# Reordering the first slot's Vector and Tensor work: weight maximum, output scales, first image's planes and the second image's sum

A Trainium2 kernel in raw Bass, reviewed for correctness before it was run.

## The reference

~~~python
import numpy as np
import jax
import jax.numpy as jnp
def _softmax(x, axis=-1):
    return jax.nn.softmax(x, axis=axis)
def _gelu(x):
    return jax.nn.gelu(x, approximate=True)
def _silu(x):
    return jax.nn.silu(x)
def _sigmoid(x):
    return jax.nn.sigmoid(x)
def _layernorm(x, axis=-1, eps=1e-05):
    m = jnp.mean(x, axis=axis, keepdims=True)
    v = jnp.var(x, axis=axis, keepdims=True)
    return (x - m) / jnp.sqrt(v + eps)
def _scatter_add(tgt, idx, src, axis=0):
    return tgt.at[idx].add(src)
def _segment_sum(src, seg, n):
    return jax.ops.segment_sum(src, seg, n)
kernel_name = 'mk_conv_preact_d1_conv_nchw256_r2_d849b3'
def setup_inputs(seed: int=0):
    np.random.seed(seed)
    _w = jnp.asarray
    def _rec_inputs():
        import jax
        import jax.numpy as jnp
        _gk = jax.random.key(seed)
        x = -0.0002091 + 1 * jax.random.normal(jax.random.fold_in(_gk, 1), (32, 128, 56, 56), jnp.float32)
        return x
    x = _rec_inputs()
    def _L0_conv_setup():
        import jax, jax.numpy as jnp
        import numpy as np
        THRESHOLD = 0.05
        def _quantize(weight, Wp, Wn):
            max_val = jnp.max(jnp.abs(weight))
            safe_max = jnp.where(max_val > 0, max_val, jnp.ones_like(max_val))
            w_norm = jnp.where(max_val > 0, weight / safe_max, weight)
            delta = THRESHOLD * jnp.max(jnp.abs(w_norm))
            tern = jnp.where(w_norm > delta, 1.0, jnp.where(w_norm < -delta, -1.0, 0.0)).astype(weight.dtype)
            wq = jnp.where(tern > 0, Wp[0] * tern, jnp.where(tern < 0, Wn[0] * tern, tern))
            return wq
        key = jax.random.key(seed)
        k1, k2, k3 = jax.random.split(key, 3)
        x = jax.random.normal(k1, (32, 128, 56, 56), dtype=jnp.float32)
        weight = jax.random.normal(k2, (128, 128, 3, 3), dtype=jnp.float32) * 0.05
        bias = jax.random.normal(k3, (128,), dtype=jnp.float32) * 0.01
        Wp = jnp.ones((1,), dtype=jnp.float32)
        Wn = jnp.ones((1,), dtype=jnp.float32)
        return {'x': x, 'weight': weight, 'bias': bias, 'Wp': Wp, 'Wn': Wn}
    _L0_conv_all = _L0_conv_setup()
    _L0_conv_in = {k: v for k, v in _L0_conv_all.items() if k in ('weight', 'bias', 'Wp', 'Wn')}
    del _L0_conv_all
    return {'x': x, 'L0_conv_weight': _L0_conv_in['weight'], 'L0_conv_bias': _L0_conv_in['bias'], 'L0_conv_Wp': _L0_conv_in['Wp'], 'L0_conv_Wn': _L0_conv_in['Wn']}
def reference(x, L0_conv_weight, L0_conv_bias, L0_conv_Wp, L0_conv_Wn):
    import jax
    import jax.numpy as jnp
    def _L0_conv_ref(x, weight, bias, Wp, Wn):
        import jax, jax.numpy as jnp
        import numpy as np
        THRESHOLD = 0.05
        def _quantize(weight, Wp, Wn):
            max_val = jnp.max(jnp.abs(weight))
            safe_max = jnp.where(max_val > 0, max_val, jnp.ones_like(max_val))
            w_norm = jnp.where(max_val > 0, weight / safe_max, weight)
            delta = THRESHOLD * jnp.max(jnp.abs(w_norm))
            tern = jnp.where(w_norm > delta, 1.0, jnp.where(w_norm < -delta, -1.0, 0.0)).astype(weight.dtype)
            wq = jnp.where(tern > 0, Wp[0] * tern, jnp.where(tern < 0, Wn[0] * tern, tern))
            return wq
        wq = _quantize(weight, Wp, Wn)
        out = jax.lax.conv_general_dilated(x, wq, window_strides=(1, 1), padding=((1, 1), (1, 1)), lhs_dilation=(1, 1), rhs_dilation=(1, 1), dimension_numbers=('NCHW', 'OIHW', 'NCHW'), feature_group_count=1)
        return out + bias[None, :, None, None]
    def _gn(v, G=32, eps=1e-05):
        B_, C_, H_, W_ = v.shape
        g = v.reshape(B_, G, C_ // G, H_, W_)
        m = jnp.mean(g, axis=(2, 3, 4), keepdims=True)
        s = jnp.var(g, axis=(2, 3, 4), keepdims=True)
        return ((g - m) / jnp.sqrt(s + eps)).reshape(v.shape)
    def _ln_c(v, eps=1e-06):
        m = jnp.mean(v, axis=1, keepdims=True)
        s = jnp.var(v, axis=1, keepdims=True)
        return (v - m) / jnp.sqrt(s + eps)
    def _ln_t(v, eps=1e-05):
        m = jnp.mean(v, axis=-1, keepdims=True)
        s = jnp.var(v, axis=-1, keepdims=True)
        return (v - m) / jnp.sqrt(s + eps)
    def _to_tokens(v):
        B_, C_, H_, W_ = v.shape
        return v.reshape(B_, C_, H_ * W_).transpose(0, 2, 1)
    def _from_tokens(t, like):
        B_, C_, H_, W_ = like.shape
        return t.transpose(0, 2, 1).reshape(B_, C_, H_, W_)
    x = x + _L0_conv_ref(_gn(x), L0_conv_weight, L0_conv_bias, L0_conv_Wp, L0_conv_Wn)
    return x
_drawn_inputs = setup_inputs
def setup_inputs(seed=0):
    import zlib
    import numpy as np
    out = dict(_drawn_inputs(seed))
    spreads = {}
    factors = {'L0_conv_bias': 174.019}
    for name, (base, spread) in spreads.items():
        noise = np.random.default_rng([zlib.crc32(name.encode()), seed]).standard_normal(out[name].shape)
        drawn = base * np.exp(spread * noise) if base else spread * noise
        out[name] = jnp.asarray(drawn.astype(out[name].dtype))
    for name, factor in factors.items():
        out[name] = (out[name] * factor).astype(out[name].dtype)
    return out
~~~

## The kernel before

This version passed the check below.

Parts that the change does not touch are left out, as marked.

~~~python
from contextlib import ExitStack
import concourse.bass as bass
from concourse import mybir
P = 128
GROUPS = 32
EPS = 1e-5
THRESHOLD = 0.05
NORM_SCALE = 256.0
VAR_SCALE = (NORM_SCALE / 2) ** -2
X_BUFS = 4
HALVES = 2
C, D, A, B = range(4)
EVEN, ODD = range(2)
BANKS = 4
VAR_COL, MEAN_COL = 510, 511
HI, LO = range(2)
PSUM_BANK = 512
WARM_UP = 6
TURNS = (0.5, -0.5, -1.0)
ALU = mybir.AluOpType
ACT = mybir.ActivationFunctionType
F16 = mybir.dt.float16
F32 = mybir.dt.float32
I32 = mybir.dt.int32
AX_X = mybir.AxisListType.X
def conv_preact_kernel(nc, x, weight, bias, wp, wn, out):
    N_IMG, CH, H, W = x.shape
    TAPS = 3
    PAIRS = W // 2
    ROWS = H // HALVES
    COLS = ROWS * PAIRS
    BANK_ROWS = H // BANKS
    BANK_COLS = BANK_ROWS * PAIRS
    FIRST_ROWS = ROWS + 1
    GROUP_N = CH // GROUPS * H * W
# ... lines 36 to 40 left out
    with ExitStack() as ctx:
        def sb(name, shape, dt=F32):
            return ctx.enter_context(nc.sbuf_tensor(name, shape, dt))
        def sem(name):
            return ctx.enter_context(nc.semaphore(name))
# ... lines 46 to 83 left out
        even_ps = ctx.enter_context(nc.psum_tensor("even_rows", [P, BANKS * PSUM_BANK], F32))
        odd_ps = ctx.enter_context(nc.psum_tensor("odd_rows", [P, BANKS * PSUM_BANK], F32))
        STATS_BANK = (BANKS - 1) * PSUM_BANK
# ... lines 87 to 183 left out
        def _(sp):
            def run(p):
# ... lines 186 to 217 left out
                def load_last_output(img):
                    for of in plane_ready + [edges_ready, sumsq_ready]:
                        sp.wait_ge(of, img.count(plus=1))
                    for h in range(HALVES):
                        sp.dma_start(half_of(x_sb[img.buf], h), in_dram(out_dram, img, h)).then_inc(last_output_loaded, 16)
                def emit(prev, now, nxt, far, third, fourth):
                    if nxt and not now:
                        for img in (nxt, far, third, fourth):
                            if img.buf != nxt.buf or img is nxt:
                                load(img, 0, first=img is nxt)
# ... lines 228 to 238 left out
                    elif prev:
                        store_last(prev)
                    if p and now and nxt and not far:
                        load_last_output(nxt)
                slots(p, sp, emit, ahead=5)
# ... lines 244 to 256 left out
        def _(pool):
# ... lines 258 to 273 left out
            def run(p):
# ... lines 275 to 302 left out
                def add_residual(img, h):
# ... lines 304 to 311 left out
                    pool.dma_start(y, of, accum_op=ALU.add).then_inc(residual_added[img.buf][h], 16)
                def emit(prev, now, nxt, far, third):
                    if now:
                        second_half_b(now, prev)
# ... lines 316 to 327 left out
        def _(act):
# ... lines 329 to 334 left out
            def run(p):
# ... lines 336 to 390 left out
                def root(img):
# ... lines 392 to 394 left out
                                         scale=VAR_SCALE).then_inc(var_ready, 1)
                    nc.scalar.activation(std[:, b], var_ps, ACT.Sqrt, bias=eps_sb[:],
                                         scale=-VAR_SCALE).then_inc(std_ready, 1)
                def emit(prev, now, nxt, far):
                    first_slot, second_slot = not now and not prev, now and not prev
                    if first_slot:
                        take_mean(nxt)
                        sum_squares(nxt)
                        centre(nxt)
                        root(nxt)
                        take_mean(far)
                        edges(nxt)
                        make_first_hi(nxt)
                        make_hi(nxt, D)
                    elif second_slot:
                        sum_squares(nxt)
                        make_hi(now, A)
                        copy_c(now)
                        make_hi(now, B)
                        root(nxt)
                        take_mean(far)
                        copy_d(now)
                        centre(nxt)
                        make_hi(nxt, C)
                        make_hi(nxt, D)
                        sum_squares(far)
                        edges(nxt)
                        make_hi(nxt, A)
                    elif now:
                        if nxt:
                            root(nxt)
                        if far:
                            take_mean(far)
                        if nxt:
                            centre(nxt)
                        make_hi(now, B)
                        copy_c(now)
                        if nxt:
                            make_hi(nxt, C)
                        if far:
                            sum_squares(far)
                        copy_d(now)
                        if nxt:
                            make_hi(nxt, D)
                            edges(nxt)
                            make_hi(nxt, A)
                slots(p, act, emit)
            run(0)
            act.wait_ge(flag_ready, 1)
            with act.If(act.value_load(differ[0:1, 0:1], min_val=0, max_val=1) != 0):
                for h in range(HALVES):
                    act.wait_ge(y_stored[1][h], N_IMG // X_BUFS * 16)
                act.dma_start(w_raw, weight.rearrange("o i h w -> o (i h w)")).then_inc(w_loaded, 16)
                run(1)
        @block.vector
        def _(dve):
            nc.vector.memset(eps_sb[:], EPS * VAR_SCALE).then_inc(zero_ready, 1)
            nc.vector.memset(neg_eps_sb[:], -EPS * VAR_SCALE).then_inc(zero_ready, 1)
            nc.vector.memset(no_bias[:], 0.0).then_inc(zero_ready, 1)
            steps = [0]
            def step(ins):
                steps[0] += 1
                ins.then_inc(w_step, 1)
                dve.wait_ge(w_step, steps[0])
            pos = w_pos[:].rearrange("p c h w -> p (c h w)")
            neg = w_neg[:].rearrange("p c h w -> p (c h w)")
            def local_max():
                dve.wait_ge(w_loaded, 16)
                nc.vector.tensor_reduce(w_absmax[:], w_raw, AX_X, ALU.max,
                                        apply_absolute_value=True).then_inc(w_max_local, 1)
            def ternary_weights():
                dve.wait_ge(w_max_turned, 1)
                step(nc.vector.tensor_reduce(w_max[:], w_max_ps, AX_X, ALU.max))
                nc.vector.tensor_scalar(above[:], w_max[:], THRESHOLD, None, ALU.mult)
                nc.vector.tensor_scalar(below[:], w_max[:], -THRESHOLD, None, ALU.mult).then_inc(w_step, 1)
                steps[0] += 1
                dve.wait_ge(scalars_loaded, 32)
                step(nc.vector.tensor_tensor(equal[:], wp_sb[:], wn_sb[:], ALU.is_equal))
                step(nc.vector.tensor_scalar(neg, w_raw, below[:], equal[:], ALU.is_lt, ALU.mult))
                nc.vector.scalar_tensor_tensor(pos, w_raw, above[:], neg, ALU.is_gt, ALU.subtract).then_inc(w_ternary, 1)
            def negative_weights():
                dve.wait_ge(w_loaded, 32)
                dve.wait_ge(w_ternary, 1)
                nc.vector.tensor_scalar(neg, w_raw, below[:], None, ALU.is_lt).then_inc(w_ternary, 1)
            def output_scales():
                nc.vector.tensor_tensor(differ[:], wp_sb[0:1, :], wn_sb[0:1, :], ALU.not_equal).then_inc(flag_ready, 1)
                nc.vector.tensor_scalar(out_scale[:, 0, 0:1], wp_sb[:], 1.0 / NORM_SCALE, None, ALU.mult)
                nc.vector.tensor_scalar(out_scale[:, 0, 1:2], wp_sb[:], -1.0 / NORM_SCALE, None, ALU.mult)
                nc.vector.tensor_scalar(out_scale[:, 1, 0:1], wn_sb[:], -1.0 / NORM_SCALE, None, ALU.mult)
                nc.vector.tensor_scalar(out_scale[:, 1, 1:2], wn_sb[:], 1.0 / NORM_SCALE, None, ALU.mult).then_inc(scale_ready, 1)
            def run(p):
                def turned_weights(js):
                    for j in js:
                        wait(dve, product_done[j], p * N_IMG * HALVES)
                        dve.wait_ge(w_turned, 4 * p + j + 1)
                        nc.vector.tensor_copy(w_lhsT[:, j].rearrange("p k c -> p (k c)"), turned_ps(j)).then_inc(w_ready, 1)
                def plane_free(img, j):
                    dve.wait_ge(x_loaded[img.buf], img.turn * 32 + 32)
                    wait(dve, lo_ready[j], img.count())
                def make_c(img):
                    dve.wait_ge(x_loaded[img.buf], img.turn * 32 + 32)
                    wait(dve, lo_ready[C], img.count(plus=-1))
                    xs = x_sb[img.buf]
                    nc.vector.scalar_tensor_tensor(plane_of(img, C)[:], columns(xs, EVEN), 1.0, columns(xs, ODD), ALU.mult, ALU.add,
                                                   accum_out=sum_of(img)).then_inc(sum_ready, 1)
                def make_first_c(img, h):
                    if h == 0:
                        dve.wait_ge(half_x_loaded, 16 * (p + 1))
                        wait(dve, lo_ready[C], img.count(plus=-1))
                    else:
                        dve.wait_ge(x_loaded[img.buf], img.turn * 32 + 32)
                    xs, rows = x_sb[img.buf], slice(h * ROWS, (h + 1) * ROWS)
                    ins = nc.vector.scalar_tensor_tensor(plane_of(img, C)[:, rows], columns(xs, EVEN)[:, rows], 1.0, columns(xs, ODD)[:, rows],
                                                         ALU.mult, ALU.add,
                                                         accum_out=sum_of(img) if h else first_sum[:])
                    if h == 0:
                        ins.then_inc(x_loaded[img.buf], 16)
                    else:
                        ins.then_inc(sum_ready, 1)
                def make_first_d(img, h):
                    plane_free(img, D)
                    rows = slice(h * ROWS, (h + 1) * ROWS)
                    ins = nc.vector.tensor_tensor(plane[D][:, rows], columns(x_sb[img.buf], ODD)[:, rows],
                                                  columns(x_sb[img.buf], EVEN)[:, rows], ALU.subtract)
                    if h:
                        ins.then_inc(plane_ready[D], 1)
                def make_d(img):
                    plane_free(img, D)
                    xs = x_sb[img.buf]
                    nc.vector.tensor_tensor(plane[D][:], columns(xs, ODD), columns(xs, EVEN),
                                            ALU.subtract).then_inc(plane_ready[D], 1)
                def make_a(img):
                    plane_free(img, A)
                    odd = columns(x_sb[img.buf], ODD)
                    nc.vector.tensor_tensor(plane[A][:, :, 1:], odd[:, :, 1:], odd[:, :, 0:PAIRS - 1],
                                            ALU.subtract).then_inc(plane_ready[A], 1)
                def first_rstd(img):
                    b = b_slice(img)
                    dve.wait_ge(std_ready, img.count(plus=1))
                    nc.vector.reciprocal(rstd0[:, b], std[:, b]).then_inc(rstd_ready, 1)
                def newton_factor(img):
                    b = b_slice(img)
                    dve.wait_ge(rstd_ready, img.count(plus=1))
                    dve.wait_ge(var_ready, img.count(plus=1))
                    nc.vector.scalar_tensor_tensor(newton[:, b], neg_var[:, b], rstd0[:, b], rstd0[:, b],
                                                   ALU.mult, ALU.mult).then_inc(newton_ready, 1)
                def scale_of_x(img):
                    b = b_slice(img)
                    dve.wait_ge(newton_ready, img.count(plus=1))
                    nc.vector.scalar_tensor_tensor(norm_scale[:, b], newton[:, b], 3.0, rstd0[:, b],
                                                   ALU.add, ALU.mult).then_inc(scale_of_x_ready, 1)
                def rstd_of_x(img):
                    first_rstd(img)
                    newton_factor(img)
                    scale_of_x(img)
                def make_lo(img, j):
                    dve.wait_ge(hi_ready[j], img.count(plus=1))
                    nc.vector.scalar_tensor_tensor(part(img, j, LO), plane_of(img, j)[:], norm_scale[:, b_slice(img)],
                                                   part(img, j, HI), ALU.mult,
                                                   ALU.subtract).then_inc(lo_ready[j], 1)
                def make_first_lo(img):
                    for h, hi, lo in ((0, half_hi_ready, half_lo_ready), (1, hi_ready[C], lo_ready[C])):
                        dve.wait_ge(hi, p + 1 if h == 0 else img.count(plus=1))
                        nc.vector.scalar_tensor_tensor(first_rows(part(img, C, LO), h), first_rows(plane_of(img, C), h),
                                                       norm_scale[:, b_slice(img)], first_rows(part(img, C, HI), h),
                                                       ALU.mult, ALU.subtract).then_inc(lo, 1)
                def output_rows(img, odd):
                    prod, other, ready, done = ((A, d_sb, d_ready, even_done), (B, c_sb, c_ready, odd_done))[odd]
                    dve.wait_ge(product_done[prod], img.half(HALVES - 1, 1, 1))
                    dve.wait_ge(ready, img.count(plus=1))
                    for h in range(HALVES):
                        wait(dve, y_stored[img.buf][h], img.turn * 16)
                    nc.vector.scalar_tensor_tensor(columns_of(y_sb[img.buf], 0, BANKS, odd), product_ps(odd),
                                                   out_scale[:, p, 0:1], other[:], ALU.mult, ALU.add).then_inc(done, 1)
                def add_half_residual(img):
                    dve.wait_ge(x_loaded[img.buf], img.turn * 32 + 32)
                    dve.wait_ge(even_done, img.count(plus=1))
                    dve.wait_ge(odd_done, img.count(plus=1))
                    y, x = [t[img.buf][:, ROWS:2 * ROWS, :] for t in (y_sb, x_sb)]
                    nc.vector.tensor_tensor(y, y, x, ALU.add).then_inc(half_residual_added, 1)
                def add_last_residual(img, h, odd):
                    if p:
                        dve.wait_ge(last_output_loaded, 32)
                    t, ready = ((d_sb, d_ready), (c_sb, c_ready))[odd]
                    dve.wait_ge(ready, img.count(plus=1))
                    b = slice(2 * h, 2 * h + 2)
                    nc.vector.tensor_tensor(t[:, b], t[:, b], columns_of(x_sb[img.buf], 2 * h, 2 * h + 2, odd), ALU.add).then_inc(last_residual, 1)
                def last_output_rows(img, b0, b1, odd, done):
                    prod, other = ((A, d_sb), (B, c_sb))[odd]
                    if b1 % 2:
                        dve.wait_ge(last_bank_done[odd], p + 1)
                    else:
                        dve.wait_ge(product_done[prod], img.half(b1 // 2 - 1, 1, 1))
                    dve.wait_ge(last_residual, 4 * p + 2 * (b0 // 2) + odd + 1)
                    wait(dve, y_stored[img.buf][b0 // 2], img.turn * 16)
                    nc.vector.scalar_tensor_tensor(columns_of(y_sb[img.buf], b0, b1, odd), product_ps(odd, b0, b1), out_scale[:, p, 0:1], other[:, b0:b1],
                                                   ALU.mult, ALU.add).then_inc(done, 1)
                def emit(prev, now, nxt, far, third):
                    first_slot, second_slot = not now and not prev, now and not prev
                    if first_slot:
                        if p == 0:
                            local_max()
                        make_first_c(nxt, 0)
                        make_first_c(nxt, 1)
                        if p == 0:
                            ternary_weights()
                            output_scales()
                        make_c(far)
                        make_first_d(nxt, 0)
                        turned_weights((C, D))
                        rstd_of_x(nxt)
                        make_first_d(nxt, 1)
                        make_first_lo(nxt)
                    elif second_slot:
                        make_a(now)
                        make_lo(now, D)
                        turned_weights((A, B))
                        make_lo(now, A)
                        make_c(far)
                        make_lo(now, B)
                        make_d(nxt)
                        first_rstd(nxt)
                        make_a(nxt)
                        newton_factor(nxt)
                        scale_of_x(nxt)
                        output_rows(now, EVEN)
                        make_lo(nxt, C)
                        make_lo(nxt, D)
                        make_c(third)
                    elif now and nxt:
                        output_rows(prev, ODD)
                        first_rstd(nxt)
                        make_lo(now, A)
                        newton_factor(nxt)
                        make_d(nxt)
                        scale_of_x(nxt)
                        make_lo(now, B)
                        make_lo(nxt, C)
                        make_a(nxt)
                        if third:
                            make_c(third)
                        output_rows(now, EVEN)
                        make_lo(nxt, D)
                    elif now:
                        output_rows(prev, ODD)
                        make_lo(now, A)
                        make_lo(now, B)
                        if p == 0:
                            add_half_residual(prev)
                        for odd in (EVEN, ODD):
                            add_last_residual(now, 0, odd)
                        last_output_rows(now, 0, 2, EVEN, first_rows_done[EVEN])
                        last_output_rows(now, 0, 2, ODD, first_rows_done[ODD])
                        for odd in (EVEN, ODD):
                            add_last_residual(now, 1, odd)
                        last_output_rows(now, 2, 3, EVEN, last_rows_done[EVEN])
                        last_output_rows(now, 2, 3, ODD, last_rows_done[ODD])
                        last_output_rows(now, 3, 4, EVEN, even_done)
                        last_output_rows(now, 3, 4, ODD, odd_done)
                slots(p, dve, emit, ahead=4)
            run(0)
            with dve.If(dve.value_load(differ[0:1, 0:1], min_val=0, max_val=1) != 0):
                negative_weights()
                run(1)
        @block.tensor
        def _(pe):
            def run(p):
                def turn_max():
                    pe.wait_ge(w_max_local, 1)
                    nc.tensor.transpose(w_max_ps, w_absmax[:].broadcast_to([P, P]), ident[:]).then_inc(w_max_turned, 1)
                def turn_weights(of):
                    pe.wait_ge(w_ternary, p + 1)
                    taps = {C: ((0, 0), (1, 0), (2, 0)), D: ((0, 1), (1, 0), (2, 1)), A: ((0, 2),), B: ((2, 2),)}
                    for j in of:
                        for kh in range(TAPS):
                            for n, (kw, t) in enumerate(taps[j]):
                                ins = nc.tensor.matmul(turned_ps(j)[:, kh * P:(kh + 1) * P],
                                                       (w_neg if p else w_pos)[:, :, kh, kw], turn[:, t],
                                                       start=n == 0, stop=n == len(taps[j]) - 1)
                        ins.then_inc(w_turned, 1)
                def warm_up():
                    for _ in range(WARM_UP):
                        nc.tensor.matmul(odd_ps[:, 0:TAPS * P], turn[:, 0],
                                         turn[:].rearrange("p k c -> p (k c)"), start=True, stop=True)
                def sum_first_mean(img):
                    pe.wait_ge(sum_ready, img.count(plus=1))
                    nc.tensor.matmul(mean_ps, group_mean[:], first_sum[:], start=True, stop=False)
                    nc.tensor.matmul(mean_ps, group_mean[:], sum_of(img), start=False,
                                     stop=True).then_inc(mean_summed, 1)
                def sum_stats(img, ahead, start=True):
                    pe.wait_ge(sumsq_ready, img.count(plus=1))
                    if ahead:
                        pe.wait_ge(sum_ready, ahead.count(plus=1))
                        nc.tensor.matmul(stats_ps, group_mean[:], sums[:, img.buf, :], start=start, stop=True,
                                         skip_group_check=not start).then_inc(var_summed, 1)
                    else:
                        nc.tensor.matmul(var_ps, group_mean[:], sums[:, img.buf, 0:1], start=True,
                                         stop=True).then_inc(var_summed, 1)
                def multiply(img, prod, b, done=None):
                    odd = prod in (D, B)
                    for kh, which in ((1, HI), (0, HI), (0, LO), (2, HI), (2, LO), (1, LO)):
                        r0 = max(b * BANK_ROWS, 1 - kh)
                        r1 = min((b + 1) * BANK_ROWS, H + 1 - kh)
                        ins = nc.tensor.matmul(product_ps(odd, b, b + 1)[:, 0, r0 - b * BANK_ROWS:r1 - b * BANK_ROWS, :],
                                               w_lhsT[:, prod, kh, :], part(img, prod, which)[:, r0 + kh - 1:r1 + kh - 1, :],
                                               start=(kh, which) == (1, HI) and prod in (C, D), stop=(kh, which) == (1, LO),
                                               skip_group_check=prod in (A, B))
                    if b % 2:
                        ins.then_inc(product_done[prod], 1)
                    elif done:
                        ins.then_inc(done, 1)
                def emit(prev, now, nxt, far):
                    first_slot, second_slot = not now and not prev, now and not prev
                    if first_slot:
                        wait(pe, odd_done, nxt.count())
                        wait(pe, even_done, nxt.count())
                        if p == 0:
                            turn_max()
                        sum_first_mean(nxt)
                        pe.wait_ge(negmean_ready, nxt.count(plus=1))
                        turn_weights((C, D))
                        sum_stats(nxt, far)
                        turn_weights((A, B))
                        warm_up()
                        pe.wait_ge(std_ready, nxt.count(plus=1))
                        pe.wait_ge(negmean_ready, far.count(plus=1))
                    if second_slot:
                        pe.wait_ge(w_ready, 4 * p + 2)
                    if now:
                        wait(pe, even_done, now.count())
                        if nxt and now.j > 1:
                            sum_stats(nxt, far)
                        if second_slot:
                            pe.wait_ge(half_lo_ready, p + 1)
                        else:
                            pe.wait_ge(lo_ready[C], now.count(plus=1))
                        multiply(now, C, 0)
                        multiply(now, C, 1)
                        if second_slot:
                            pe.wait_ge(lo_ready[C], now.count(plus=1))
                        multiply(now, C, 2)
                        if now.j == 1:
                            sum_stats(nxt, far)
                        if nxt and now.j:
                            pe.wait_ge(std_ready, nxt.count(plus=1))
                        if far and now.j:
                            pe.wait_ge(negmean_ready, far.count(plus=1))
                        multiply(now, C, 3)
                        wait(pe, odd_done, now.count())
                        pe.wait_ge(lo_ready[D], now.count(plus=1))
                        multiply(now, D, 0)
                        multiply(now, D, 1)
                        if second_slot:
                            pe.wait_ge(w_ready, 4 * p + 4)
                        multiply(now, D, 2)
                        multiply(now, D, 3)
                        pe.wait_ge(lo_ready[A], now.count(plus=1))
                        pe.wait_ge(c_ready, now.count(plus=1))
                        multiply(now, A, 0)
                        multiply(now, A, 1)
                        if second_slot:
                            sum_stats(nxt, far, start=False)
                        if nxt:
                            multiply(now, A, 2)
                            if second_slot:
                                pe.wait_ge(std_ready, nxt.count(plus=1))
                                pe.wait_ge(negmean_ready, far.count(plus=1))
                            multiply(now, A, 3)
                        pe.wait_ge(lo_ready[B], now.count(plus=1))
                        pe.wait_ge(d_ready, now.count(plus=1))
                        multiply(now, B, 0)
                        multiply(now, B, 1)
                        if not nxt:
                            multiply(now, A, 2, done=last_bank_done[EVEN])
                        multiply(now, B, 2, done=None if nxt else last_bank_done[ODD])
                        if not nxt:
                            multiply(now, A, 3)
                        multiply(now, B, 3)
                slots(p, pe, emit)
            pe.wait_ge(consts_ready, 2 + len(TURNS))
            run(0)
            pe.wait_ge(flag_ready, 1)
            with pe.If(pe.value_load(differ[0:1, 0:1], min_val=0, max_val=1) != 0):
                run(1)
_INS = ['x', 'L0_conv_weight', 'L0_conv_bias', 'L0_conv_Wp', 'L0_conv_Wn']
def kernel(**inputs):
    import numpy as _np
    import concourse.bacc as _bacc
    from concourse import mybir as _mybir
    from concourse.bass_utils import run_bass_kernel_spmd as _run
    nc = _bacc.Bacc("TRN2", target_bir_lowering=False, num_devices=1)
    arrays, args = {}, []
    for name in _INS:
        a = _np.ascontiguousarray(inputs[name])
        arrays[f"in_{name}_dram"] = a
        args.append(nc.dram_tensor(f"in_{name}_dram", a.shape, _mybir.dt.from_np(a.dtype), kind="ExternalInput").ap())
    shape = inputs['x'].shape
    args.append(nc.dram_tensor("out_0_dram", shape, _mybir.dt.float32, kind="ExternalOutput").ap())
    conv_preact_kernel(nc, *args)
    r = _run(nc, [arrays], core_ids=[0])
    return r.results[0]["out_0_dram"]
~~~

## The change

The change shortens the pipeline's start-up by putting the first image's critical chain ahead of weight preparation. The Vector engine forms the first image's C plane before the weight maximum. It then fills the time while the maximum is transposed with the output scales and the first half of plane D, and moves the second image's C plane to the end of the slot. The Tensor engine sums the first mean before it transposes the weight maximum, so the mean is available earlier.

~~~diff
--- before.py
+++ after.py
@@ -591,21 +591,21 @@
                                                    ALU.mult, ALU.add).then_inc(done, 1)
                 def emit(prev, now, nxt, far, third):
                     first_slot, second_slot = not now and not prev, now and not prev
                     if first_slot:
-                        if p == 0:
-                            local_max()
                         make_first_c(nxt, 0)
                         make_first_c(nxt, 1)
                         if p == 0:
+                            local_max()
+                            output_scales()
+                        make_first_d(nxt, 0)
+                        if p == 0:
                             ternary_weights()
-                            output_scales()
-                        make_c(far)
-                        make_first_d(nxt, 0)
+                        make_first_d(nxt, 1)
                         turned_weights((C, D))
                         rstd_of_x(nxt)
-                        make_first_d(nxt, 1)
                         make_first_lo(nxt)
+                        make_c(far)
                     elif second_slot:
                         make_a(now)
                         make_lo(now, D)
                         turned_weights((A, B))
@@ -707,11 +707,11 @@
                     first_slot, second_slot = not now and not prev, now and not prev
                     if first_slot:
                         wait(pe, odd_done, nxt.count())
                         wait(pe, even_done, nxt.count())
+                        sum_first_mean(nxt)
                         if p == 0:
                             turn_max()
-                        sum_first_mean(nxt)
                         pe.wait_ge(negmean_ready, nxt.count(plus=1))
                         turn_weights((C, D))
                         sum_stats(nxt, far)
                         turn_weights((A, B))
~~~

## The check

The check is the build for the chip, then a run in the instruction-level simulator with its race detector on. The run must end, and the outputs must be finite and agree with the reference within bounds. The ways it can end:

A. it passes
B. a data race: two accesses to the same memory (SBUF, PSUM or DRAM) that nothing orders, a PSUM bank conflict among them
C. a semaphore race: a wait that different increments can meet, or an increment or clear that is not ordered with a wait and can change what the wait sees
D. deadlock or hang: instructions wait on each other for ever, whether the build finds the cycle, the simulator stops, or the run times out
E. NaN or inf turns up in an output or on the way
F. wrong values: finite, but they differ from the reference by more than the check allows
G. a read of memory that was never written or still holds another tile's data, or an access out of bounds
H. the build refuses the kernel: no space, an operand or instruction that the hardware rules do not allow, or a check of the builder such as low-precision accumulation
I. the chip stops the program with an error

## The review, before the run

**Least trusted: `output_scales()` against the loads of `wp_sb` and `wn_sb`.**
- The only Vector wait for these loads is `dve.wait_ge(scalars_loaded, 32)`, inside `ternary_weights()`.
- Before the change, `output_scales()` came after that call and was covered by it. Now it follows `local_max()` and precedes `ternary_weights()`.
- Its first instruction is `tensor_tensor(differ[:], wp_sb[0:1, :], wn_sb[0:1, :], ...)`. Four more instructions then read the same tensors to fill `out_scale`.
- By then the Vector engine has waited on `half_x_loaded`, `x_loaded[0]` and `w_loaded >= 16`. None of these is the semaphore of the scalar DMAs.
- The Trainium skill ("DMA: Bandwidth & Descriptors") says a shared queue or engine does not order DMA writes, and that only the full completion count shows the data has landed. The arrivals of the x and weight loads that it waited for therefore prove nothing about the scalars.
- The tiny loads may well land before image 0, so the values could be right. The DMA write and the Vector read are still unordered, and a happens-before detector reports that at the read.
- The issuing code is among the omitted lines. It would close this gap if an issuer waited for `scalars_loaded` before starting the x or weight load, which is unlikely.

**Second fault, later in the same slot: a cycle through `make_c(far)`.** With p = 0, nxt = image 0 and far = image 1:
1. `sum_stats(nxt, far)` on PE executes `pe.wait_ge(sum_ready, ahead.count(plus=1))`, which needs 2. `make_first_c(nxt, 1)` supplies 1, and the second increment comes from `make_c(far)`.
2. `make_c(far)` now follows `rstd_of_x(nxt)`, whose first wait is `std_ready >= 1`.
3. `std_ready` comes from ACT's `root(nxt)`, which reads `var_ps`. Its wait is not shown, but it must be `var_summed`, which only `sum_stats` increments.
4. `sum_stats` is still waiting for step 1.

DVE waits for ACT, ACT for PE, and PE for DVE. In the old order `make_c(far)` preceded `rstd_of_x`, so the chain was open. If the run gets past the scalar reads, it stops here. The scalar reads execute earlier and depend on none of these three waits, so an online race report comes first.

**Checked and found safe:**
- `local_max()` after `make_first_c`: PE's `sum_first_mean` needs only `sum_ready` at 1, then `turn_max` waits for `w_max_local`. DVE reaches `w_max_turned` after supplying both, so there is no cycle here.
- `sum_first_mean` before `turn_max`: the mean group closes with `stop=True` before the transpose, so no accumulation is interrupted. In the old order PE could already write `mean_ps` while DVE read `w_max_ps`, which suggests that they sit in different banks.
- `turn_weights((C, D))` waits for `w_ternary`, which DVE signals after reading `w_max_ps`. `turned_weights((C, D))` needs `w_turned` at 2, issued before `sum_stats`, so that part still advances.
- Both halves of `make_first_d` keep `plane_free(img, D)`. `plane_ready[D]` is still raised once, after the second half.
- `w_step` counts: `output_scales` never touches `w_step`, so the targets in `ternary_weights` are unchanged.
- `flag_ready` and `scale_ready` are still raised once each.
- Shapes, dtypes, allocation and arithmetic are untouched. The second pass omits `output_scales` but has the same `make_c(far)` cycle.

The two candidates are close. The cycle is close to certain from the visible code. The forecast turns on the detector reporting the earlier unordered read before the simulation stalls.

Chances: A 1%, B 50%, C 1%, D 43%, E 1%, F 1%, G 2%, H 1%, I 0%.

Forecast: B

## The result

The version read memory that it had not written, or went out of bounds.

~~~text
RuntimeError: Attempt to read data for sbuf tensor wn_sb (id: 35) accessed memory that's uninitialized
~~~

## The repair

A later version passed the same check. Against the failing version:

~~~diff
--- before.py
+++ after.py
@@ -471,18 +471,19 @@
                 dve.wait_ge(scalars_loaded, 32)
                 step(nc.vector.tensor_tensor(equal[:], wp_sb[:], wn_sb[:], ALU.is_equal))
                 step(nc.vector.tensor_scalar(neg, w_raw, below[:], equal[:], ALU.is_lt, ALU.mult))
                 nc.vector.scalar_tensor_tensor(pos, w_raw, above[:], neg, ALU.is_gt, ALU.subtract).then_inc(w_ternary, 1)
             def negative_weights():
                 dve.wait_ge(w_loaded, 32)
                 dve.wait_ge(w_ternary, 1)
                 nc.vector.tensor_scalar(neg, w_raw, below[:], None, ALU.is_lt).then_inc(w_ternary, 1)
             def output_scales():
+                dve.wait_ge(scalars_loaded, 32)
                 nc.vector.tensor_tensor(differ[:], wp_sb[0:1, :], wn_sb[0:1, :], ALU.not_equal).then_inc(flag_ready, 1)
                 nc.vector.tensor_scalar(out_scale[:, 0, 0:1], wp_sb[:], 1.0 / NORM_SCALE, None, ALU.mult)
                 nc.vector.tensor_scalar(out_scale[:, 0, 1:2], wp_sb[:], -1.0 / NORM_SCALE, None, ALU.mult)
                 nc.vector.tensor_scalar(out_scale[:, 1, 0:1], wn_sb[:], -1.0 / NORM_SCALE, None, ALU.mult)
                 nc.vector.tensor_scalar(out_scale[:, 1, 1:2], wn_sb[:], 1.0 / NORM_SCALE, None, ALU.mult).then_inc(scale_ready, 1)
             def run(p):
                 def turned_weights(js):
                     for j in js:
                         wait(dve, product_done[j], p * N_IMG * HALVES)
@@ -594,23 +595,23 @@
                     if first_slot:
                         make_first_c(nxt, 0)
                         make_first_c(nxt, 1)
                         if p == 0:
                             local_max()
                             output_scales()
                         make_first_d(nxt, 0)
                         if p == 0:
                             ternary_weights()
+                        make_c(far)
                         make_first_d(nxt, 1)
                         turned_weights((C, D))
                         rstd_of_x(nxt)
                         make_first_lo(nxt)
-                        make_c(far)
                     elif second_slot:
                         make_a(now)
                         make_lo(now, D)
                         turned_weights((A, B))
                         make_lo(now, A)
                         make_c(far)
                         make_lo(now, B)
                         make_d(nxt)
                         first_rstd(nxt)
~~~

## Which parts matter

Each of these was run through the same check:

- only the part of the repair at lines 480 to 480 (from `nc.vector.tensor_tensor(differ[:], wp_sb[0:1, :], wn_sb[0:1, :], ALU.n`) of the failing version: deadlocked ("DeadlockException: Deadlock detected! / simulate(): machine quiescent with 42 timeline(s) still parked — deadlock: /   core 0 I-1131: parked on SemWait { wait: SyncWait { sync_type: semaphore, id: 142, ant_name: Some("var_summed"), wait_mode: sem_ge_imm, wait_value: Some(1), wait_reg: None }, receive_overhead_ns: 8 }")
- only the part of the repair at lines 603 to 603 (from `make_first_d(nxt, 1)`) of the failing version: read memory that it had not written, or went out of bounds, as before
- only the part of the repair at lines 607 to 607 (from `make_c(far)`) of the failing version: read memory that it had not written, or went out of bounds, as before
- the repair without its part at lines 480 to 480 (from `nc.vector.tensor_tensor(differ[:], wp_sb[0:1, :], wn_sb[0:1, :], ALU.n`) of the failing version: read memory that it had not written, or went out of bounds, as before
- the repair without its part at lines 603 to 603 (from `make_first_d(nxt, 1)`) of the failing version: deadlocked ("DeadlockException: Deadlock detected! / simulate(): machine quiescent with 42 timeline(s) still parked — deadlock: /   core 0 I-1131: parked on SemWait { wait: SyncWait { sync_type: semaphore, id: 142, ant_name: Some("var_summed"), wait_mode: sem_ge_imm, wait_value: Some(1), wait_reg: None }, receive_overhead_ns: 8 }")
- the repair without its part at lines 607 to 607 (from `make_c(far)`) of the failing version: failed with a data race ("RaceCondition: Single-core race (core 0) / READ(sums) without proper synchronization with prior op WRITE(sums) which is DVE instruction #34, but this READ is only synchronized with DVE instructions through #33. / Prior Instruction I-2249 : DVE TensorScalarPtr wait:S[lo_ready0]>=1 out=[dt.float32@plane0_set:[[1568, 128], [1, 1568]], dt.float32@sums_set+3:[[8, 128], [1, 1]]] in=[dt.float32@x2_set:[[3136, 128], [2, 1568]], 1, dt.float32@x2_set+1:[[3136, 128], [2, 1568]]] op0=AluOpType.mult reverse0=False op1=AluOpType.add reverse1=False apply_transpose=Fals")

## Why

**The fault that fired.** `wp_sb` and `wn_sb` are filled by DMA. On the Vector engine the only wait for those loads is `dve.wait_ge(scalars_loaded, 32)`, inside `ternary_weights()`. Before the change, `output_scales()` ran after that call and relied on its wait. The change places it directly after `local_max()`, ahead of `ternary_weights()`.

At that point the Vector engine has waited on `half_x_loaded`, `x_loaded` and `w_loaded`, which say nothing about the scalars. The first instruction of `output_scales()` to read `wn_sb` is the comparison into `differ`. When `output_scales()` ran, the load of `wn_sb` had not yet written all that it reads, so the simulator stopped with "sbuf tensor wn_sb (id: 35) accessed memory that's uninitialized".

**What cures it.** The added `dve.wait_ge(scalars_loaded, 32)` at the head of `output_scales()` removes this error. With it alone, the run goes past the read and deadlocks later. Every partial repair without it reads unwritten memory as before. It is a real cure, because it orders the read after both loads.

**The second fault.** The same change moved `make_c(far)` to the end of the first slot, and this closes a cycle in the first pass:

- On the Vector engine, `rstd_of_x(nxt)` comes first in code order and waits for `std_ready`. `make_c(far)` comes after it and would raise `sum_ready` to 2; `make_first_c(nxt, 1)` has raised it to 1.
- On the Tensor engine, `sum_stats(nxt, far)` waits for `sum_ready` with `ahead.count(plus=1)`, which is 2 for the second image. Only after that does its matmul raise `var_summed`.
- On the Scalar engine, `root(nxt)` reads `var_ps` and raises `std_ready`. Its wait is left out above, but the message shows an instruction parked on `var_summed` at 1.

So Vector waits for Scalar, Scalar for Tensor, and Tensor for an instruction that stands behind Vector's own wait.

**The two lines that cure the second fault.** The repair adds `make_c(far)` before `rstd_of_x(nxt)` and deletes the one at the end. Both are needed:

- Without the added call, the slot has no `make_c(far)` at all, and the same deadlock appears.
- Without the deletion, the second image's C plane is made twice. The duplicate raises `sum_ready` to 3. In the second slot, PE's wait in `sum_stats(nxt, far, start=False)` is then met before `make_c` of the third image has run. Before that, PE's last wait on a semaphore that the Vector engine raises is the one on `lo_ready[A]` (the wait on `c_ready` after it is for the Scalar engine). It covers `make_lo(now, A)`, the call just before that `make_c`. This fits the message that the read of `sums` is synchronised through #33 while the write is #34. The definition of `count` is left out, so these numbers follow from its use.

**Not involved.** The later `local_max()`, the earlier `make_first_d` calls and the move of `turn_max()` behind `sum_first_mean(nxt)` all stay in the passing version.

**Not settled.** The message names only `wn_sb`. Whether `wp_sb` had landed, and when the two loads were issued, is not shown.

## On a chip

Yes, it could do harm: nothing in the printed code holds the read until the scalar loads land, so `differ` and `out_scale` could be built from whatever SBUF held before. The Trainium skill page "DMA: Bandwidth & Descriptors" supports this, since only the full completion count shows that the data has landed; whether the loads would win on a chip is not shown. The second fault follows from the order of waits in the code, so it would hang a chip as well.

## The review in hindsight

The review named the cause exactly: `output_scales()` now precedes the only Vector wait on `scalars_loaded`. It chose B, however, and gave G 2%. The step that went wrong is "The tiny loads may well land before image 0, so the values could be right", which took it as likely that the data would be there, though the issuing lines are left out, and so put nearly all the weight of this fault on a race report.

The printed lines show no other writer of `wp_sb` or `wn_sb`, and these reads come in the first slot of the first pass. A load that is still in flight therefore leaves never-written bytes, which the simulator refuses. A missing wait on a tensor's first fill should have put G beside B. When the loads were issued lies in lines left out above.

The second finding, the cycle through `make_c(far)`, was right. The run with only the added wait confirmed it, and the failing run stopped at the scalar tensors, as the review's claim that those reads come first implies.

## What to carry to other kernels

When a block of instructions is moved up, list the waits that the code it used to follow performed for it; a block that has no wait of its own may have been living on a neighbour's. If the unguarded read is the first use of a buffer filled by DMA, expect a read of unwritten memory as readily as a race report. When a producer is moved down, check each wait it now stands behind for a chain through other engines that needs its own increment. Moving a producer means exactly one copy: here zero copies deadlocked, and two let a counting wait be met early.
